# A change to a kernel

A Trainium2 kernel in Tile. Each change is traced through the code before it is run; then its result is given, and at the end why.

## The inputs

The reference program's inputs, by name, type and shape:

~~~text
x: float32 [6250, 128]
src: int32 [100000]
dst: int32 [100000]
edge_attr_16: float32 [100000, 16]
L0_gnn_Wk: float32 [128, 128]
L0_gnn_bk: float32 [128]
L0_gnn_Wq: float32 [128, 128]
L0_gnn_bq: float32 [128]
L0_gnn_Wv: float32 [128, 128]
L0_gnn_bv: float32 [128]
L0_gnn_Wa: float32 [128, 128]
L0_gnn_ba: float32 [128]
L0_gnn_rel_att: float32 [8, 16, 16]
L0_gnn_rel_msg: float32 [8, 16, 16]
L0_gnn_rel_pri: float32 [8]
L0_gnn_skip: float32 [1]
L1_gnn_We: float32 [16, 128]
L1_gnn_be: float32 [128]
L1_gnn_W1: float32 [4, 128, 128]
L1_gnn_b1: float32 [4, 128]
L1_gnn_W2: float32 [4, 128, 128]
L1_gnn_b2: float32 [4, 128]
L1_gnn_gamma: float32 [4, 128]
L1_gnn_beta: float32 [4, 128]
L2_gnn_W1: float32 [128, 128]
L2_gnn_b1: float32 [128]
L2_gnn_W2: float32 [128, 128]
L2_gnn_b2: float32 [128]
L3_gnn_W: float32 [128, 128]
L3_gnn_W_self: float32 [128, 128]
~~~

## The kernel

This version passes the check below. Parts that the changes do not touch are left out, as marked.

~~~python
from contextlib import ExitStack
import concourse.bass as bass
import concourse.tile as tile
from concourse import mybir
from concourse.masks import make_identity
from concourse._compat import with_exitstack
F32 = mybir.dt.float32
I32 = mybir.dt.int32
AF = mybir.ActivationFunctionType
ALU = mybir.AluOpType
AX = mybir.AxisListType
PSUM = bass.MemoryType.PSUM
DRAM = bass.MemoryType.DRAM
P = 128
N = 6250
E = 100000
D = 128
NB = 49
NFULL = N // P
NTAIL = N - NFULL * P
H = 8
DK = D // H
EC = 16
LAYERS = 4
# ... lines 25 to 34 left out
RW = 2 + EC
CW = D + H + 1
@with_exitstack
def general(ctx: ExitStack, tc: tile.TileContext, a: dict, out: bass.AP):
# ... lines 39 to 41 left out
    ident = const.tile([P, P], F32)
# ... lines 43 to 50 left out
        nc.sync.dma_start(t, bass.AP(tensor=v.tensor, offset=v.offset, ap=[[0, P], [1, n]]))
        return t
    x_sb = const.tile([P, NB, D], F32)
    h_sb = const.tile([P, NB, D], F32)
# ... lines 55 to 64 left out
    rec_d = dram.tile([NT * P, RW], I32, name="rec_d")
    rec_view = rec_d.rearrange("(p t) w -> p t w", t=NT)
# ... lines 67 to 72 left out
        with tc.tile_pool(name="sort", bufs=1) as sp, tc.tile_pool(name="sortw", bufs=3) as sw, \
# ... lines 74 to 162 left out
        with tc.tile_pool(name="slots", bufs=2) as sp:
# ... lines 164 to 175 left out
        st = pool.tile([P, 6], F32, name="bnst")
# ... lines 177 to 185 left out
        for c0, c1 in CHUNKS:
# ... lines 187 to 192 left out
        pt = psum.tile([P, 4, P], F32, name="pt")
# ... lines 194 to 199 left out
        oh = pool.tile([P, Q, P], F32, name="oh")
# ... lines 201 to 213 left out
        before = users.setdefault(engine.engine, [])
# ... lines 215 to 221 left out
        ps = psum.tile([P, Q // G, w], F32, name="agg")
# ... lines 223 to 235 left out
        with tc.tile_pool(name="l0", bufs=1) as lp:
# ... lines 237 to 271 left out
                        pt = pp.tile([P, 4, P], F32, name="pt")
# ... lines 273 to 275 left out
                        pw = pp.tile([P, 3, D], F32, name="pq")
# ... lines 277 to 295 left out
                            pq = pp.tile([P, 3, D], F32, name="pq")
# ... lines 297 to 303 left out
                with tc.tile_pool(name="pa", bufs=3) as ep, \
# ... lines 305 to 316 left out
                        pq = pp.tile([P, Q, D], F32, name="pq")
# ... lines 318 to 403 left out
    acc = accp.tile([P, NB, D], F32)
    def layer1():
        pre = "L1_gnn_"
        with tc.tile_pool(name="l1", bufs=1) as lp:
# ... lines 408 to 432 left out
                    pt = pp.tile([P, 4, P], F32, name="pt")
# ... lines 434 to 451 left out
                        ev = ep.tile([P, Q, D], F32, name="ev")
# ... lines 453 to 499 left out
        with tc.tile_pool(name=name, bufs=3) as ep, \
# ... lines 501 to 507 left out
        with tc.tile_pool(name="l2", bufs=1) as lp:
# ... lines 509 to 544 left out
    def layer3():
        pre = "L3_gnn_"
        with tc.tile_pool(name="l3", bufs=1) as lp:
# ... lines 548 to 551 left out
            with tc.tile_pool(name="l3d", bufs=3) as dp, \
                    tc.tile_pool(name="l3dp", bufs=2, space=PSUM) as pp:
# ... lines 554 to 569 left out
F16 = mybir.dt.float16
BF16 = mybir.dt.bfloat16
T = 784
G4 = 4
NG4 = T // G4
GE = G4 * P
EP = T * P
NN = NB * P
W = 96
WMAX = NN - W
PB = 16
PN = PB * P
NQ = PB * NB
HP = 7
NH = NQ // HP
SC = 456
SE = SC * P
SK = 19
TB = 440
GB = TB // G4
NTB = T - TB
DUMP = NQ * P
CT = 14
CE = CT * P
# ... lines 594 to 602 stand in the diff
# ... lines 603 to 610 left out
def fast(ctx: ExitStack, tc: tile.TileContext, a: dict, out: bass.AP, bad):
    nc = tc.nc
    const = ctx.enter_context(tc.tile_pool(name="f_const", bufs=1))
    dram = ctx.enter_context(tc.tile_pool(name="f_dram", bufs=1, space=DRAM))
    row = lambda ap: ap.rearrange("(o e) -> o e", o=1)
    ident = const.tile([P, P], F32, name="ident")
# ... lines 617 to 623 left out
    ident_h = const.tile([P, P], F16, name="ident_h")
    nc.vector.tensor_copy(ident_h, ident)
    col_h = const.tile([P, P], F16, name="col_h")
    nc.vector.tensor_copy(col_h, col)
    ones_h = const.tile([P, 1], F16, name="ones_h")
# ... lines 629 to 635 left out
        nc.sync.dma_start(t, bass.AP(tensor=v.tensor, offset=v.offset, ap=[[0, P], [1, n]]))
# ... lines 637 to 641 left out
    w2_i = const.tile([1, NG4], I32, name="w2_i")
    wd_i = const.tile([1, NG4], I32, name="wd_i")
    ld_all = const.tile([P, NQ], F32, name="ld_all")
# ... lines 645 to 651 left out
    rec_d = dram.tile([DUMP + SE, RW], F32, name="rec_d")
    rec_view = rec_d[:DUMP, :].rearrange("(l q) w -> l q w", q=NQ)
    ohs_d = dram.tile([P, NQ, P], F16, name="ohs_d")
    a_d = dram.tile([P, NQ, P], F16, name="a_d")
    ea_d = dram.tile([P, NQ, D], F32, name="ea_d")
# ... lines 657 to 659 left out
    def windows(engine, table, top, g):
# ... lines 661 to 663 left out
        before = users.setdefault(engine.engine, [])
        if len(before) < 8:
            return load()
        with tc.issue_after(before[-8]):
            return load()
# ... lines 669 to 676 stand in the diff
                self.ws = windows(self.engine, self.table, self.top, self.at * 4)
            return self.ws[g % 4]
    def block_stats(pool, src, b):
        st = pool.tile([P, 6], F32, name="bnst", bufs=4)
# ... lines 681 to 690 left out
    def load_edges(psum):
        with tc.tile_pool(name="f_ld", bufs=1) as lp:
# ... lines 693 to 708 left out
            for ap, o in ((srcp[:], tmp), (dstp[OFF:OFF + EP], dstf)):
                raw = lp.tile([TR, T // TR, P], I32, name="raw", bufs=2)
                nc.sync.dma_start(raw, ap.rearrange("(k q e) -> q k e", q=TR, e=P))
                rf = lp.tile([TR, T // TR, P], F32, name="rf", bufs=2)
# ... lines 713 to 719 stand in the diff
                                   pt[:, :n, :TR])
# ... lines 721 to 724 left out
            w_b = lp.tile([P, NG4], F32, name="w_b")
            nc.vector.tensor_scalar(w_b, w0, float(WMAX), None, op0=ALU.min)
            nc.vector.tensor_copy(w_i, w_b[0:1, :])
            nc.vector.tensor_scalar(wd_i, w_b[0:1, :], float(DEGB), float(-DEGB), op0=ALU.max,
                                    op1=ALU.add)
# ... lines 730 to 737 stand in the diff
            HG = NG4 // 2
            rr = lp.tile([HG, 2, GE], I32, name="rr")
# ... lines 740 to 747 left out
    def conditions():
        dst = a["dst"]
        nc.vector.memset(bad, 0.0)
        with tc.tile_pool(name="f_cond", bufs=1) as pool:
# ... lines 752 to 779 left out
            b = pool.tile([1, 4], I32, name="fl_b")
            for i, e in enumerate((SE, TB * P - 1, TB * P)):
# ... lines 782 to 787 stand in the diff
                t2 = pool.tile([LAYERS, D], F32, name="fl2_" + n)
                nc.vector.tensor_scalar(t2, t, -1.0, None, op0=ALU.mult)
                nc.vector.tensor_tensor(t, t, t2, ALU.max)
                m = pool.tile([LAYERS, 2], F32, name="fl_m" + n)
                nc.vector.tensor_reduce(m[:, 0:1], t, AX.X, ALU.max)
# ... lines 793 to 807 stand in the diff
            tq = sp.tile([P, SC], F32, name="tq")
            ok = sp.tile([P, SC], F32, name="ok")
            with tc.tile_pool(name="f_key", bufs=1) as kp:
# ... lines 811 to 838 left out
            key_d = dram.tile([SC, P], F16, name="key_d")
# ... lines 840 to 846 stand in the diff
                nc.scalar.copy(r, pt[:QT])
                nc.sync.dma_start(o.rearrange("(k q) e -> q k e", q=QT), r)
            before = sp.tile([P, P], F16, name="before")
            nc.vector.tensor_scalar(before, col, rowi, None, op0=ALU.is_lt)
            ohb = sp.tile([P, SC, PB], F16, name="ohb")
            cum = sp.tile([NB, PB, SC + 1], F16, name="cum")
            with tc.tile_pool(name="f_hist", bufs=1) as hp:
# ... lines 854 to 863 left out
                    ph = psum.tile([P, SK, PB], F32, name="pq")
# ... lines 865 to 869 left out
                zero = hp.tile([NB, SC + 1], F16, name="zero")
                nc.vector.memset(zero, 0.0)
# ... lines 872 to 884 stand in the diff
                sr = sp.tile([NB, n], F16, name="sr")
                nc.sync.dma_start(sr, bass.AP(tensor=sb_d.tensor, offset=sb_d.offset + c * P,
# ... lines 887 to 891 left out
                pb = psum.tile([P, SK, PB], F32, name="pq")
# ... lines 893 to 909 left out
                nc.vector.scalar_tensor_tensor(rank, rank, float(NQ), tq[:, cs], op0=ALU.mult,
                                               op1=ALU.add)
# ... lines 912 to 929 stand in the diff
        for j in range(HP):
            nc.sync.dma_start(we[j * EC:(j + 1) * EC, j, :], a["L1_gnn_We"])
        be = a["L1_gnn_be"]
        nc.sync.dma_start(we[HP * EC:, :, :],
                          bass.AP(tensor=be.tensor, offset=be.offset, ap=[[0, 1], [0, HP], [1, D]]))
# ... lines 935 to 946 stand in the diff
        K = HP * EC
# ... lines 948 to 993 stand in the diff
        for z in zs:
            nc.vector.memset(z, 0.0)
# ... lines 996 to 1002 stand in the diff
                              eav[t * P:(t + n) * P, :].rearrange("(t e) c -> e t c", e=P))
            if n < HP:
                nc.vector.memset(z[:, n * EC:K], 0.0)
                nc.sync.dma_start(z[:E - full * P, n * EC:(n + 1) * EC], eav[full * P:, :])
# ... lines 1007 to 1012 stand in the diff
        q_tab = dram.tile([NN, D], F32, name="q_tab")
        v_d = dram.tile([P, T, D], F32, name="v_d")
        with tc.tile_pool(name="f_l0", bufs=1) as lp, \
                tc.tile_pool(name="f_w0", bufs=3) as wk, \
                tc.tile_pool(name="f_p0", bufs=2, space=PSUM) as psum:
            load_edges(psum)
            wa = lp.tile([P, D], F32, name="wa")
            with tc.tile_pool(name="f_l0w", bufs=1) as wp:
# ... lines 1021 to 1032 left out
                for i, (w, r) in enumerate((("k", "rel_att"), ("v", "rel_msg"))):
# ... lines 1034 to 1038 left out
                    w0 = wp.tile([P, D], F32, name=f"w0{w}")
# ... lines 1040 to 1046 stand in the diff
                    pw = psum.tile([P, 4, P], F32, name="pq")
# ... lines 1048 to 1060 left out
                for c0, c1 in CHUNKS4:
# ... lines 1062 to 1072 left out
                    hc = wp.tile([P, 4, D], F32, name="hc", bufs=2)
# ... lines 1074 to 1080 stand in the diff
                    nc.scalar.copy(hT[:, :n, :], pt[:, :n, :])
# ... lines 1082 to 1084 left out
                        pq = psum.tile([P, 3, D], F32, name="pq")
# ... lines 1086 to 1093 left out
                                                   op0=ALU.mult, op1=ALU.add)
# ... lines 1095 to 1101 stand in the diff
            win_v = Windows(nc.vector, w_i)
            held = {}
            def scores(g):
# ... lines 1105 to 1126 left out
                pq = psum.tile([P, G4, D], F32, name="pq")
# ... lines 1128 to 1133 left out
                while t < end:
# ... lines 1135 to 1138 left out
                    for k, (c0, c1) in enumerate(PARTS):
                        if c0 - 1 <= c <= c1:
# ... lines 1141 to 1147 stand in the diff
                nc.vector.tensor_scalar(shift[s], col, rowi, float(s), op0=ALU.subtract,
                                        op1=ALU.is_equal)
                none[s] = lp.tile([P, 1], F32, name="none" + nm)
                nc.vector.tensor_scalar(none[s], rowi, float(s % P), -BIG, op0=op, op1=ALU.mult)
            with tc.tile_pool(name="f_l0e", bufs=1) as l2:
# ... lines 1153 to 1155 left out
                degp = psum.tile([P, PB], F32, name="degp", bufs=1)
                def softmax(k, att):
                    c0, c1 = PARTS[k]
                    L = c1 - c0 + 2
                    M = L * H
# ... lines 1161 to 1164 left out
                    with tc.tile_pool(name=f"f_sm{k}", bufs=1) as sp:
# ... lines 1166 to 1173 left out
                        first, last = flag[:M, :CE], flag[:M, 1:]
                        f = f[:M, :CE]
                        s = sp.tile([P, CE], F32, name="s")[:M]
# ... lines 1177 to 1183 stand in the diff
                            nc.scalar.copy(s[:, i * P:(i + n) * P], pt[:M, :n, :])
                        def carried(o, flags, v, back, op0, op1, empty):
                            r = (lambda t: t[:, ::-1]) if back else (lambda t: t)
                            z = slice(0, K) if back else slice(CE - K, CE)
                            nc.vector.tensor_tensor_scan(r(o[:, z]), r(flags[:, z]), r(v[:, z]), empty,
# ... lines 1189 to 1195 stand in the diff
                                nc.vector.tensor_tensor(c[:M], pc[:M], none[by][:M], ALU.add)
# ... lines 1197 to 1207 left out
                        nc.vector.tensor_tensor(s, s, m, ALU.mult)
# ... lines 1209 to 1215 stand in the diff
                                nc.scalar.copy(att4[:, i + q, :, :],
                                               pt[:, q, H:M - H].rearrange("p (j h) -> p j h", h=H))
                def values(g, att, t):
                    v = l2.tile([P, G4, D], F32, name="v", bufs=3)
                    nc.sync.dma_start(v, v_d[:, g * G4:(g + 1) * G4, :])
                    v4 = v.rearrange("p t (h d) -> p (t h) d", h=H)
                    at = att[:, t:t + G4, :].rearrange("p t h -> p (t h)")
                    nc.vector.tensor_tensor(v4, v4, at[:, :, None].to_broadcast([P, G4 * H, DK]),
                                            ALU.mult)
                    oh = l2.tile([P, G4, W], F32, name="oh", bufs=3)
# ... lines 1226 to 1251 stand in the diff
                    acc[:, b0 * P:b1 * P].rearrange("f (b l) -> f b l", l=P))
# ... lines 1253 to 1256 left out
                    po = psum.tile([P, 4, D], F32, name="pq")
# ... lines 1258 to 1263 left out
    layer0()
# ... lines 1265 to 1275 stand in the diff
        nc.vector.scalar_tensor_tensor(o[:, 1, c0:c1, :], src, XS, o[:, 0, c0:c1, :],
# ... lines 1277 to 1280 left out
    def natural_scatter(g, msg):
        oh = wk.tile([P, G4, W], F32, name="oh")
        t = (g - GB) * G4
        nc.vector.tensor_tensor(oh, col[:, None, :W].to_broadcast([P, G4, W]),
                                rel2[:, t:t + G4, None].to_broadcast([P, G4, W]), ALU.is_equal)
# ... lines 1286 to 1292 stand in the diff
        if edges:
            nc.sync.dma_start(t, en_d[:, (g - GB) * G4:(g - GB + 1) * G4, :])
        for j in range(G4):
            c = g * G4 + j
            off = bass.IndirectOffsetOnAxis(ap=src_row[:, c:c + 1], axis=0)
            if edges:
                nc.gpsimd.indirect_dma_start(out=t[:, j, :], out_offset=None, in_=tabs[i % 2][:],
                                             in_offset=off, compute_op=ALU.add)
            else:
                nc.gpsimd.indirect_dma_start(out=t[:, j, :], out_offset=None, in_=tabs[i % 2][:],
                                             in_offset=off)
# ... lines 1304 to 1320 stand in the diff
            if j >= len(pool_steps) or (i < len(pe_steps) and
                                        i * len(pool_steps) <= j * len(pe_steps)):
                pe_steps[i]()
                i += 1
# ... lines 1325 to 1331 stand in the diff
        with tc.tile_pool(name="f_l1", bufs=1) as lp:
# ... lines 1333 to 1336 left out
            b1 = lp.tile([P, LAYERS], F32, name="b1")
# ... lines 1338 to 1341 left out
            with tc.tile_pool(name="f_b2", bufs=1) as bp:
# ... lines 1343 to 1362 left out
                    publish(0, c0, c1)
# ... lines 1364 to 1370 stand in the diff
                                     start=True, stop=True)
                    dv = deg[:, bass.ds(win(g), W)]
                    used(nc.vector, nc.vector.tensor_tensor(dv, dv, ps[0:1, :], ALU.add))
                pd = psum.tile([P, 4, P], F32, name="pn")
                for b in range(PB, NB):
                    n0 = b * P - DEGB
                    nc.tensor.matmul(pd[:, 0, b:b + 1], deg[:, n0:n0 + P], one[0:1, :],
                                     start=True, stop=True)
                nc.vector.tensor_copy(dinv[:, PB:, 0], pd[:, 0, PB:NB])
                nc.vector.tensor_scalar(dinv, dinv, 1.0, None, op0=ALU.add)
# ... lines 1381 to 1391 stand in the diff
                    nc.tensor.matmul(p1[:, :n, :], w1[:, l, :], hT, start=True, stop=True)
                    s = wk.tile([P, 4, P], F32, name="sT")
                    nc.scalar.activation(s[:, :n, :], p1[:, :n, :], AF.Silu, bias=b1[:, l:l + 1])
                    p2 = psum.tile([P, 4, D], F32, name="pn")
                    for b in range(n):
                        nc.tensor.matmul(p2[:, b, :], ones3, b2[:, ls], start=True, stop=False)
                        nc.tensor.matmul(p2[:, b, :], s[:, b, :], w2[:, l, :],
                                         start=False, stop=True)
                    y = h_sb[:, c0:c1, :]
                    nc.vector.tensor_tensor(y, y, p2[:, :n, :], ALU.add)
                    for b in range(c0, c1):
                        block_stats(wk, h_sb[:, b, :], b)
                def finish(b0, b1_):
                    inverse_roots(b0, b1_)
                    for c0, c1 in chunks_of(b0, b1_):
                        n = c1 - c0
                        for b in range(c0, c1):
                            normalized(h_sb[:, b, :], h_sb[:, b, :], b)
                        hc = h_sb[:, c0:c1, :]
                        nc.vector.tensor_tensor(hc, hc, gamma[:, None, ls].to_broadcast([P, n, D]),
                                                ALU.mult)
                        nc.vector.tensor_tensor(hc, hc, beta[:, None, ls].to_broadcast([P, n, D]),
                                                ALU.add)
# ... lines 1415 to 1428 stand in the diff
                    nc.scalar.dma_start(ev, ea_d[:, q:q + HP, :])
                    oh = lp.tile([P, HP, P], F32, name="boh", bufs=2)
                    nc.vector.tensor_tensor(oh, col[:, None, :].to_broadcast([P, HP, P]),
                                            ld_all[:, q:q + HP, None].to_broadcast([P, HP, P]),
                                            ALU.is_equal)
                    for j, n in ((0, 4), (4, 3)):
                        pg = psum.tile([P, 4, D], F32, name="pg", bufs=3)
                        for i in range(n):
                            for k in range(2):
                                nc.tensor.matmul(pg[:, i, :], sT[:, j + i, :],
                                                 xs[l % 2][:, k, s0 + j + i, :], start=(k == 0),
                                                 stop=(k == 1))
                        nc.vector.tensor_tensor(ev[:, j:j + n, :], ev[:, j:j + n, :], pg[:, :n, :],
                                                ALU.add)
                    nc.scalar.activation(ev, ev, AF.Relu)
# ... lines 1444 to 1466 stand in the diff
                banks["agg"] = psum.tile([P, 4, P], F32, name="aggp", bufs=2)
                if loop:
                    for j in range(4):
                        nc.tensor.matmul(banks["agg"][:, j, :], h_sb[:, d + j, :], ident,
                                         start=(j == 0), stop=False)
            ab = ap.tile([P, 4, HP, P], F16, name="ab", bufs=3)
# ... lines 1473 to 1475 left out
                    nc.tensor.matmul(banks["agg"], xs[i % 2][:, k, s + j, :], ab[:, :, j, :],
                                     start=not loop and s + j + k == 0,
                                     stop=s + j == NB - 1 and k == 1)
            if s + HP == NB:
# ... lines 1480 to 1491 stand in the diff
# ... lines 1492 to 1500 left out
            top = lp.tile([P, NB], F32, name="top")
# ... lines 1502 to 1519 left out
                pc = psum.tile([P, 4, D], F32, name="pn")
# ... lines 1521 to 1551 left out
                pt = psum.tile([P, 4, P], F32, name="pn")
# ... lines 1553 to 1556 left out
                po = psum.tile([P, 4, D], F32, name="pn")
# ... lines 1558 to 1571 left out
    with tc.tile_pool(name="flag", bufs=1) as pool:
        bad = pool.tile([P, 16], F32, name="bad")
# ... lines 1574 to 1578 left out
        with tc.tile_pool(name="flag_p", bufs=1, space=PSUM) as pp:
# ... lines 1580 to 1610 left out
~~~

## The check

Each version is built for the chip and then run in the instruction-level simulator with its race detector on. The run must end, and the outputs must be finite and agree with the reference within bounds. A version can fail by a data race, a semaphore race, a deadlock, NaN or inf, wrong values, a read of memory that it has not written, or a refusal by the build. The simulator fills memory that was never written with NaN and refuses most reads of bytes that still belong to an earlier tile. Tile gives a tile its slot at its first write; tiles of one tag take their slots in the order in which the code first writes them, while other ready work may be reordered; a deadlock over slots is found when the kernel is built.

## Change 1, to the kernel above

~~~diff
--- before.py
+++ after.py
@@ -594,9 +594,12 @@
 NCH = T // CT
 PARTS = ((0, 14), (14, 28), (28, 42), (42, 56))
 CPM = 14
+G0 = 53
+SCATTER_RATE = 0.4
 OFF = CE + 1
 DPAD = OFF + EP + CE + 2
 GD = GB - 1
+SEGS = ((GB, 139, PB, 26), (139, 162, 24, 35), (162, 182, 33, 43), (182, NG4, 41, NB))
 DEGB = PN - P
 XS = 64.0
 XMAX = 1000.0
@@ -669,8 +672,8 @@
     def used(engine, i):
         users[engine.engine].append(i.ins)
     class Windows:
-        def __init__(self, engine, table, base=0):
-            self.engine, self.table, self.top, self.at = engine, table, WMAX - base, None
+        def __init__(self, engine, table, top=WMAX):
+            self.engine, self.table, self.top, self.at = engine, table, top, None
         def __call__(self, g):
             if g // 4 != self.at:
                 self.at = g // 4
@@ -713,7 +716,7 @@
                 nc.vector.tensor_copy(rf, raw)
                 for k in range(0, T // TR, 4):
                     n = min(4, T // TR - k)
-                    pt = psum.tile([P, 4, P], F32, name="pt")
+                    pt = psum.tile([P, 4, P], F32, name="pt", bufs=1)
                     for i in range(n):
                         nc.tensor.transpose(pt[:, i, :TR], rf[:, k + i, :], ident[:TR, :TR])
                     nc.scalar.copy(o[:, k * TR:(k + n) * TR].rearrange("p (k q) -> p k q", q=TR),
@@ -730,8 +733,11 @@
             by_group = lambda t: t.rearrange("p (g t) -> p g t", t=G4)
             nc.vector.tensor_tensor(by_group(rel), by_group(dstf),
                                     w_b[:, :, None].to_broadcast([P, NG4, G4]), ALU.subtract)
-            nc.vector.tensor_scalar(w_b, w_b, float(PN), None, op0=ALU.max)
-            nc.vector.tensor_scalar(w2_i, w_b[0:1, :], float(-PN), None, op0=ALU.add)
+            for g0, g1, b0, _ in SEGS:
+                wg = w_b[:, g0:g1]
+                nc.vector.tensor_scalar(wg, wg, float(b0 * P), None, op0=ALU.max)
+                nc.vector.tensor_scalar(w2_i[:, g0:g1], wg[0:1, :], float(-b0 * P), None,
+                                        op0=ALU.add)
             nc.vector.tensor_tensor(by_group(rel2), by_group(dstf[:, TB:]),
                                     w_b[:, GB:, None].to_broadcast([P, NG4 - GB, G4]),
                                     ALU.subtract)
@@ -782,6 +788,16 @@
                 nc.scalar.dma_start(b[:, i:i + 1], row(dst[e:e + 1]))
             for i, (v, op) in enumerate(((PN, ALU.is_lt), (PN, ALU.is_ge), (DEGB, ALU.is_lt))):
                 nc.vector.tensor_scalar(bad[0:1, 3 + i:4 + i], b[:, i:i + 1], float(v), None, op0=op)
+            sg = pool.tile([1, 2 * len(SEGS) - 2], I32, name="fl_s")
+            sf = pool.tile([1, 2 * len(SEGS) - 2], F32, name="fl_sf")
+            for i in range(1, len(SEGS)):
+                g0 = SEGS[i][0]
+                for k, (e, v, op) in enumerate(((g0 * GE - 1, SEGS[i - 1][3] * P, ALU.is_ge),
+                                                (g0 * GE, SEGS[i][2] * P, ALU.is_lt))):
+                    j = 2 * i - 2 + k
+                    nc.scalar.dma_start(sg[:, j:j + 1], row(dst[e:e + 1]))
+                    nc.vector.tensor_scalar(sf[:, j:j + 1], sg[:, j:j + 1], float(v), None, op0=op)
+            nc.vector.tensor_reduce(bad[0:1, 10:11], sf, AX.X, ALU.max)
             for i, n in enumerate(("gamma", "beta")):
                 t = pool.tile([LAYERS, D], F32, name="fl_" + n)
                 nc.scalar.dma_start(t, a["L1_gnn_" + n])
@@ -793,15 +809,20 @@
                 nc.vector.tensor_scalar(bad[:LAYERS, 6 + i:7 + i], m[:, 0:1],
                                         XMAX / 2 / (float(D) ** 0.5 if i == 0 else 1.0), None,
                                         op0=ALU.is_gt)
-    def sort_edges(psum):
-        with tc.tile_pool(name="f_sort", bufs=1) as sp:
+    class Sort:
+        def __init__(self, kept, sp, psum):
+            self.kept, self.sp, self.psum = kept, sp, psum
+            self.lanes = kept.tile([P, SC, 2], F32, name="lanes")
+            self.slot = kept.tile([P, SC], I32, name="slot")
+            self.last = None
+        def keys(self):
+            sp, psum, lanes = self.sp, self.psum, self.lanes
             NPAD = 56
             pad = sp.tile([P, NPAD, RW], F32, name="pad")
             nc.gpsimd.memset(pad, 0.0)
             nc.gpsimd.memset(pad[:, :, 1:2], -1.0)
             for c in range(0, NQ, NPAD):
                 nc.sync.dma_start(rec_view[:, c:c + NPAD, :], pad)
-            lanes = sp.tile([P, SC, 2], F32, name="lanes")
             key = sp.tile([P, SC], F32, name="key")
             sb = sp.tile([P, SC], F32, name="sb")
             blk_h = sp.tile([P, SC], F16, name="blk_h")
@@ -840,7 +861,7 @@
             sb_d = dram.tile([SC, P], F16, name="sb_d")
             QT = SC // 4
             for t, o in ((sb, sb_d), (key, key_d)):
-                pt = psum.tile([P, 4, P], F32, name="pt")
+                pt = psum.tile([P, 4, P], F32, name="pt", bufs=1)
                 for i in range(4):
                     nc.tensor.transpose(pt[:QT, i, :], t[:, i * QT:(i + 1) * QT], ident)
                 r = sp.tile([QT, 4, P], F16, name="keyrow", bufs=2)
@@ -872,13 +893,19 @@
                 for b in range(PB):
                     nc.vector.tensor_tensor_scan(cum[:, b, :], cum[:, b, :], zero, 0.0,
                                                  ALU.add, ALU.max)
+            self.key, self.tq, self.ok, self.cum, self.ohb, self.before = key, tq, ok, cum, ohb, before
+            self.key_d, self.sb_d = key_d, sb_d
             most = sp.tile([NB, 1], F32, name="most")
             nc.vector.tensor_reduce(most, cum[:, :, SC], AX.X, ALU.max)
             nc.vector.tensor_scalar(bad[:NB, 8:9], most, float(P), None, op0=ALU.is_gt)
+        def ranks(self):
+            sp, psum, slot = self.sp, self.psum, self.slot
+            key, tq, ok, cum, ohb, before = (self.key, self.tq, self.ok, self.cum, self.ohb,
+                                             self.before)
+            key_d, sb_d = self.key_d, self.sb_d
             dump = sp.tile([P, SC], F32, name="dump")
             nc.gpsimd.iota(dump, pattern=[[1, SC]], base=DUMP, channel_multiplier=SC,
                            allow_small_or_imprecise_dtypes=True)
-            slot = sp.tile([P, SC], I32, name="slot")
             for c in range(0, SC, SK):
                 cs = slice(c, c + SK)
                 n = SK * P
@@ -912,18 +939,20 @@
                 nc.vector.tensor_tensor(rank, rank, dump[:, cs], ALU.subtract)
                 nc.vector.tensor_tensor(rank, rank, good, ALU.mult)
                 nc.vector.tensor_tensor(slot[:, cs], rank, dump[:, cs], ALU.add)
-            eav = a["edge_attr_16"][:SE, :].rearrange("(p t) w -> p t w", t=SC)
-            for t in range(SC):
-                if t % SK == 0:
-                    rec = sp.tile([P, SK, RW], F32, name="rec", bufs=6)
-                    nc.scalar.dma_start(rec[:, :, 2:], eav[:, t:t + SK, :])
-                    nc.scalar.copy(rec[:, :, :2], lanes[:, t:t + SK, :])
+        def scatter(self, c):
+            rec = self.kept.tile([P, SK, RW], F32, name="rec", bufs=5)
+            nc.scalar.dma_start(rec[:, :, 2:], a["edge_attr_16"][:SE, :].rearrange(
+                "(p t) w -> p t w", t=SC)[:, c:c + SK, :])
+            nc.scalar.copy(rec[:, :, :2], self.lanes[:, c:c + SK, :])
+            for t in range(SK):
                 st = nc.gpsimd.indirect_dma_start(
-                    out=rec_d[:], out_offset=bass.IndirectOffsetOnAxis(ap=slot[:, t:t + 1], axis=0),
-                    in_=rec[:, t % SK, :], in_offset=None)
-                if t:
+                    out=rec_d[:], out_offset=bass.IndirectOffsetOnAxis(
+                        ap=self.slot[:, c + t:c + t + 1], axis=0),
+                    in_=rec[:, t, :], in_offset=None)
+                if self.last is not None:
                     tc.declare_no_dep(st.ins, group="slots", reason="every edge has its own slot")
                 tc.add_to_no_dep_group("slots", st.ins)
+                self.last = st
     def edge_weights(pool):
         we = pool.tile([HP * EC + 1, HP, D], F32, name="we")
         nc.vector.memset(we, 0.0)
@@ -935,12 +964,12 @@
         return we
     def embedded(pool, psum, z, we, o):
         K = HP * EC + 1
-        pt = psum.tile([P, 4, P], F32, name="pt")
-        nc.tensor.transpose(pt[:K, 0, :], z, ident)
+        pt = psum.tile([P, P], F32, name="pz", tag="ps", bufs=1)
+        nc.tensor.transpose(pt[:K, :], z, ident)
         zT = pool.tile([K, P], F32, name="zT", bufs=2)
-        nc.scalar.copy(zT, pt[:K, 0, :])
+        nc.scalar.copy(zT, pt[:K, :])
         for j, n in ((0, 4), (4, 3)):
-            pe = psum.tile([P, 4, D], F32, name="pq")
+            pe = psum.tile([P, 4, D], F32, name="pe", bufs=1)
             nc.tensor.matmul(pe[:, :n, :], zT, we[:, j:j + n, :], start=True, stop=True)
             nc.scalar.activation(o[:, j:j + n, :], pe[:, :n, :], AF.Silu)
     def bucket_setup(pool, psum, we, degp):
@@ -948,46 +977,50 @@
         zs = [pool.tile([P, K + 1], F32, name=f"z{i}") for i in range(2)]
         for z in zs:
             nc.vector.memset(z[:, K:], 1.0)
-        for b in range(PB):
+        held = {}
+        def step(b, s):
             q0 = b * NB
-            r = pool.tile([P, NB, RW], F32, name="r", bufs=2)
-            nc.sync.dma_start(r, rec_view[:, q0:q0 + NB, :])
-            nc.vector.tensor_copy(ld_all[:, q0:q0 + NB], r[:, :, 1])
-            l_h = pool.tile([P, NB, 2], F16, name="l_h", bufs=2)
-            nc.vector.tensor_copy(l_h, r[:, :, :2])
-            for s in range(0, NB, HP):
-                q = q0 + s
-                oh = []
-                for i, nm in ((0, "so"), (1, "do")):
-                    t = pool.tile([P, HP, P], F16, name=nm, bufs=2)
-                    nc.vector.tensor_tensor(t, col_h[:, None, :].to_broadcast([P, HP, P]),
-                                            l_h[:, s:s + HP, i:i + 1].to_broadcast([P, HP, P]),
-                                            ALU.is_equal)
-                    oh.append(t)
-                so, do = oh
-                pt = psum.tile([P, HP, P], F16, name="pth", tag="pt")
-                for j in range(HP):
-                    nc.tensor.transpose(pt[:, j, :], so[:, j, :], ident_h)
-                sT = pool.tile([P, HP, P], F16, name="sT", bufs=2)
-                nc.scalar.activation(sT, pt, AF.Copy, scale=1.0 / XS)
-                nc.sync.dma_start(ohs_d[:, q:q + HP, :], sT)
-                an = pool.tile([P, HP, P], F16, name="an", bufs=2)
-                for j, n in ((0, 4), (4, 3)):
-                    pa = psum.tile([P, 4, P], F32, name="agg")
-                    for i in range(n):
-                        nc.tensor.matmul(pa[:, i, :], so[:, j + i, :], do[:, j + i, :],
-                                         start=True, stop=True)
-                    nc.scalar.activation(an[:, j:j + n, :], pa[:, :n, :], AF.Copy, scale=1.0 / XS)
-                nc.sync.dma_start(a_d[:, q:q + HP, :], an)
-                for j in range(HP):
-                    nc.tensor.matmul(degp[:, b:b + 1], do[:, j, :], ones_h, start=s + j == 0,
-                                     stop=s + j == NB - 1)
-                z = zs[q // HP % 2]
-                nc.vector.tensor_copy(z[:, :K].rearrange("p (t c) -> p t c", c=EC),
-                                      r[:, s:s + HP, 2:])
-                ev = pool.tile([P, HP, D], F32, name="ev", bufs=2)
-                embedded(pool, psum, z, we, ev)
-                nc.scalar.dma_start(ea_d[:, q:q + HP, :], ev)
+            if s == 0:
+                r = pool.tile([P, NB, RW], F32, name="r", bufs=2)
+                nc.sync.dma_start(r, rec_view[:, q0:q0 + NB, :])
+                nc.vector.tensor_copy(ld_all[:, q0:q0 + NB], r[:, :, 1])
+                l_h = pool.tile([P, NB, 2], F16, name="l_h", bufs=2)
+                nc.vector.tensor_copy(l_h, r[:, :, :2])
+                held["r"], held["l"] = r, l_h
+            r, l_h = held["r"], held["l"]
+            q = q0 + s
+            oh = []
+            for i, nm in ((0, "so"), (1, "do")):
+                t = pool.tile([P, HP, P], F16, name=nm, bufs=2)
+                nc.vector.tensor_tensor(t, col_h[:, None, :].to_broadcast([P, HP, P]),
+                                        l_h[:, s:s + HP, i:i + 1].to_broadcast([P, HP, P]),
+                                        ALU.is_equal)
+                oh.append(t)
+            so, do = oh
+            pt = psum.tile([P, HP, P], F16, name="pth", tag="ps", bufs=1)
+            for j in range(HP):
+                nc.tensor.transpose(pt[:, j, :], so[:, j, :], ident_h)
+            sT = pool.tile([P, HP, P], F16, name="sT", bufs=2)
+            nc.scalar.activation(sT, pt, AF.Copy, scale=1.0 / XS)
+            nc.sync.dma_start(ohs_d[:, q:q + HP, :], sT)
+            an = pool.tile([P, HP, P], F16, name="an", bufs=2)
+            for j, n in ((0, 4), (4, 3)):
+                pa = psum.tile([P, 4, P], F32, name="pa", bufs=1)
+                for i in range(n):
+                    nc.tensor.matmul(pa[:, i, :], so[:, j + i, :], do[:, j + i, :],
+                                     start=True, stop=True)
+                nc.scalar.activation(an[:, j:j + n, :], pa[:, :n, :], AF.Copy, scale=1.0 / XS)
+            nc.sync.dma_start(a_d[:, q:q + HP, :], an)
+            for j in range(HP):
+                nc.tensor.matmul(degp[:, b:b + 1], do[:, j, :], ones_h, start=s + j == 0,
+                                 stop=s + j == NB - 1)
+            z = zs[q // HP % 2]
+            nc.vector.tensor_copy(z[:, :K].rearrange("p (t c) -> p t c", c=EC),
+                                  r[:, s:s + HP, 2:])
+            ev = pool.tile([P, HP, D], F32, name="ev", bufs=2)
+            embedded(pool, psum, z, we, ev)
+            nc.scalar.dma_start(ea_d[:, q:q + HP, :], ev)
+        return [lambda b=b, s=s: step(b, s) for b in range(PB) for s in range(0, NB, HP)]
     def natural_setup(pool, psum, we):
         K = HP * EC
         zs = [pool.tile([P, K + 1], F32, name=f"zn{i}") for i in range(2)]
@@ -996,7 +1029,7 @@
             nc.vector.memset(z[:, K:], 1.0)
         eav = a["edge_attr_16"]
         full = E // P
-        for i, t in enumerate(list(range(TB, T - HP, HP)) + [T - HP]):
+        def step(i, t):
             z = zs[i % 2]
             n = min(HP, full - t)
             nc.sync.dma_start(z[:, :n * EC].rearrange("p (t c) -> p t c", c=EC),
@@ -1007,6 +1040,8 @@
             ev = pool.tile([P, HP, D], F32, name="ev", bufs=2)
             embedded(pool, psum, z, we, ev)
             nc.scalar.dma_start(en_d[:, t - TB:t - TB + HP, :], ev)
+        return [lambda i=i, t=t: step(i, t)
+                for i, t in enumerate(list(range(TB, T - HP, HP)) + [T - HP])]
     def layer0():
         pre = "L0_gnn_"
         kv_tab = dram.tile([NN, 2 * D], F32, name="kv_tab")
@@ -1040,7 +1075,7 @@
                     nc.sync.dma_start(w0, a[pre + "W" + w])
                     b0 = wp.tile([P, 1], F32, name=f"b0{w}")
                     nc.sync.dma_start(b0, a[pre + "b" + w].rearrange("(p o) -> p o", o=1))
-                    pt = psum.tile([P, 4, P], F32, name="pt")
+                    pt = psum.tile([P, 4, P], F32, name="pt", bufs=1)
                     nc.tensor.transpose(pt[:, 0, :], w0, ident)
                     w0t = wp.tile([P, D], F32, name=f"w0t{w}")
                     nc.scalar.copy(w0t, pt[:, 0, :])
@@ -1074,7 +1109,7 @@
                     for b in range(c0, c1):
                         normalized(hc[:, b - c0, :], xc[:, b - c0, :], b)
                     nc.scalar.activation(hc[:, :n, :], hc[:, :n, :], AF.Relu)
-                    pt = psum.tile([P, 4, P], F32, name="pt")
+                    pt = psum.tile([P, 4, P], F32, name="pt", bufs=1)
                     for b in range(n):
                         nc.tensor.transpose(pt[:, b, :], hc[:, b, :], ident)
                     hT = wp.tile([P, 4, P], F32, name="hT", bufs=2)
@@ -1095,7 +1130,6 @@
                     nc.vector.tensor_tensor(xc[:, :n, :], xc[:, :n, :],
                                             ba[:, None, :].to_broadcast([P, n, D]), ALU.add)
                     nc.sync.dma_start(xb_d[:, c0:c1, :], xc[:, :n, :])
-            conditions()
             scs = [lp.tile([P, CT, CPM + 2, H], F32, name=f"sc{i}") for i in range(2)]
             nc.vector.memset(scs[0][:, :, 0, :], 0.0)
             win_q = Windows(nc.sync, w_i)
@@ -1141,7 +1175,12 @@
                             nc.vector.tensor_reduce(scs[k % 2][:, i:i + n, c - c0 + 1, :], pd,
                                                     AX.X, ALU.add)
                     t += n
-            sort_edges(psum)
+            with tc.tile_pool(name="f_sort", bufs=1) as sp:
+                sort = Sort(lp, sp, psum)
+                sort.keys()
+                for g in range(G0):
+                    scores(g)
+                sort.ranks()
             shift, none = {}, {}
             for s, op, nm in ((H, ALU.is_lt, "u"), (-H, ALU.is_ge, "d")):
                 shift[s] = lp.tile([P, P], F32, name="shift" + nm)
@@ -1177,7 +1216,7 @@
                         m = sp.tile([P, CE], F32, name="m")[:M]
                         for i in range(0, CT, 4):
                             n = min(4, CT - i)
-                            pt = psum.tile([P, 4, P], F32, name="pt")
+                            pt = psum.tile([P, 4, P], F32, name="pt", bufs=1)
                             for q in range(n):
                                 nc.tensor.transpose(
                                     pt[:M, q, :], sc[:, i + q, :L, :].rearrange("p j h -> p (j h)"), ident)
@@ -1189,7 +1228,7 @@
                                                          op0, op1)
                             end = o[:, 0:1] if back else o[:, CE - 1:]
                             by = -H if back else H
-                            pc = psum.tile([P, 1], F32, name="misc", bufs=1)
+                            pc = psum.tile([P, 1], F32, name="pc", tag="pt", bufs=1)
                             nc.tensor.matmul(pc[:M], shift[by][:M, :M], end, start=True, stop=True)
                             c = sp.tile([P, 1], F32, name="c", bufs=2)
                             if op0 == ALU.add:
@@ -1209,7 +1248,7 @@
                         att4 = att[:, :(c1 - c0) * CT, :].rearrange("p (j i) h -> p i j h", i=CT)
                         for i in range(0, CT, 4):
                             n = min(4, CT - i)
-                            pt = psum.tile([P, 4, P], F32, name="pt")
+                            pt = psum.tile([P, 4, P], F32, name="pt", bufs=1)
                             for q in range(n):
                                 nc.tensor.transpose(pt[:, q, :M], s[:, (i + q) * P:(i + q + 1) * P],
                                                     ident[:M, :M])
@@ -1226,26 +1265,47 @@
                     nc.vector.tensor_tensor(oh, col[:, None, :W].to_broadcast([P, G4, W]),
                                             rel[:, g * G4:(g + 1) * G4, None].to_broadcast([P, G4, W]),
                                             ALU.is_equal)
-                    ps = psum.tile([P, W], F32, name="agg")
+                    ps = psum.tile([P, W], F32, name="agg", bufs=1)
                     for j in range(G4):
                         nc.tensor.matmul(ps, v[:, j, :], oh[:, j, :], start=(j == 0),
                                          stop=(j == G4 - 1))
                     av = acc[:, bass.ds(win_v(g), W)]
                     used(nc.vector, nc.vector.tensor_tensor(av, av, ps, ALU.add))
-                done = 0
                 with tc.tile_pool(name="f_set", bufs=1) as set_pool:
-                    for k, (c0, c1) in enumerate(PARTS):
-                        n = min(NG4, -(-((c1 + 1) * CT) // G4))
-                        for g in range(done, n):
-                            scores(g)
-                        done = n
-                        att = l2.tile([P, CPM * CT, H], F32, name="att", bufs=2)
-                        softmax(k, att)
-                        for g in range(c0 * CT // G4, c1 * CT // G4):
-                            values(g, att, g * G4 - c0 * CT)
-                        if k == 0:
-                            bucket_setup(set_pool, psum, we, degp)
-                            natural_setup(set_pool, psum, we)
+                    scatters = [lambda c=c: sort.scatter(c) for c in range(0, SC, SK)]
+                    setups = (bucket_setup(set_pool, psum, we, degp) +
+                              natural_setup(set_pool, psum, we))
+                    queue = []
+                    ready = {min(NG4, -(-((c1 + 1) * CT) // G4)) - 1: k
+                             for k, (_, c1) in enumerate(PARTS)}
+                    n_set, due = len(setups), 0.0
+                    def emit(g):
+                        if g in ready:
+                            k = ready[g]
+                            c0, c1 = PARTS[k]
+                            att = l2.tile([P, CPM * CT, H], F32, name="att", bufs=2)
+                            softmax(k, att)
+                            queue.extend((v, att, v * G4 - c0 * CT)
+                                         for v in range(c0 * CT // G4, c1 * CT // G4))
+                    emit(G0 - 1)
+                    for g in range(G0, NG4):
+                        scores(g)
+                        due += SCATTER_RATE
+                        while scatters and due >= 1:
+                            scatters.pop(0)()
+                            due -= 1
+                        if not scatters:
+                            for _ in range(-(-len(setups) // (NG4 - g))):
+                                setups.pop(0)()
+                        emit(g)
+                        for _ in range(2 if len(queue) > 49 else 1):
+                            if queue:
+                                values(*queue.pop(0))
+                    for st in setups:
+                        st()
+                    while queue:
+                        values(*queue.pop(0))
+                    conditions()
                 nc.vector.tensor_copy(dinv[:, :PB, 0], degp)
                 by_block = lambda b0, b1: (
                     acc[:, :PN].rearrange("f (l b) -> f b l", b=PB)[:, b0:b1, :] if b1 <= PB else
@@ -1265,11 +1325,13 @@
     res = ctx.enter_context(tc.tile_pool(name="f_res", bufs=1))
     wk = ctx.enter_context(tc.tile_pool(name="f_wk", bufs=2))
     psum = ctx.enter_context(tc.tile_pool(name="f_ps", bufs=2, space=PSUM))
-    acc = res.tile([P, NN - PN], F32, name="acc")
+    accs = [res.tile([P, (b1 - b0) * P + W], F32, name=f"acc{i}")
+            for i, (_, _, b0, b1) in enumerate(SEGS)]
+    segment_of = lambda g: [g0 <= g < g1 for g0, g1, _, _ in SEGS].index(True)
     h_sb = res.tile([P, NB, D], F32, name="h_sb")
     xs = [res.tile([P, 2, NB, D], F16, name=f"xs{i}") for i in range(2)]
     tabs = [dram.tile([NN, D], F32, name=f"x_tab{i}") for i in range(2)]
-    win_a = Windows(nc.vector, w2_i, PN)
+    win_a = Windows(nc.vector, w2_i)
     def split(o, src, c0, c1):
         n = c1 - c0
         nc.scalar.activation(o[:, 0, c0:c1, :], src, AF.Copy, scale=XS)
@@ -1286,7 +1348,10 @@
         ps = psum.tile([P, W], F32, name="agg", bufs=1)
         for j in range(G4):
             nc.tensor.matmul(ps, msg[:, j, :], oh[:, j, :], start=(j == 0), stop=(j == G4 - 1))
-        av = acc[:, bass.ds(win_a(g), W)]
+        k = segment_of(g)
+        top = (SEGS[k][3] - SEGS[k][2]) * P
+        av = accs[k][:, bass.ds(nc.s_assert_within(
+            win_a(g), 0, top, skip_runtime_bounds_check_because="else bad is set"), W)]
         used(nc.vector, nc.vector.tensor_tensor(av, av, ps, ALU.add))
     def natural_messages(i, g, edges):
         t = wk.tile([P, G4, D], F32, name="xg", bufs=6)
@@ -1304,17 +1369,31 @@
         if edges:
             nc.scalar.activation(t, t, AF.Relu)
         return t
-    def own(c0, c1, loop):
+    def clear():
+        for t in accs:
+            nc.any.memset(t, 0.0)
+    def segment_chunks(k):
+        b0 = SEGS[k][2]
+        b1 = NB if k == len(SEGS) - 1 else SEGS[k + 1][2]
+        return chunks_of(b0, b1)
+    def join(k):
+        if k:
+            n = (SEGS[k - 1][3] - SEGS[k][2]) * P
+            o = (SEGS[k][2] - SEGS[k - 1][2]) * P
+            nc.vector.tensor_tensor(accs[k][:, :n], accs[k][:, :n], accs[k - 1][:, o:o + n],
+                                    ALU.add)
+    def own(k, c0, c1, loop):
         n = c1 - c0
-        av = acc[:, c0 * P - PN:c1 * P - PN].rearrange("f (b l) -> f b l", l=P)
+        b0 = SEGS[k][2]
+        av = accs[k][:, (c0 - b0) * P:(c1 - b0) * P].rearrange("f (b l) -> f b l", l=P)
+        if not loop:
+            return av
         t = wk.tile([P, 4, P], F32, name="aT")
-        if loop:
-            pt = psum.tile([P, 4, P], F32, name="pn")
-            for b in range(n):
-                nc.tensor.transpose(pt[:, b, :], h_sb[:, c0 + b, :], ident)
-            nc.vector.tensor_tensor(t[:, :n, :], pt[:, :n, :], av, ALU.add)
-            return t[:, :n, :]
-        return av
+        pt = psum.tile([P, 4, P], F32, name="pn")
+        for b in range(n):
+            nc.tensor.transpose(pt[:, b, :], h_sb[:, c0 + b, :], ident)
+        nc.vector.tensor_tensor(t[:, :n, :], pt[:, :n, :], av, ALU.add)
+        return t[:, :n, :]
     def interleaved(pe_steps, pool_steps):
         i = j = 0
         while i < len(pe_steps) or j < len(pool_steps):
@@ -1325,7 +1404,7 @@
             else:
                 pool_steps[j]()
                 j += 1
-    BATCHES = ((0, 4), (4, 8), (8, 12), (12, 16), (16, 32), (32, 49))
+    BATCHES = ((0, 4), (4, 8), (8, 12), (12, 16), (16, 24), (24, 33), (33, 41), (41, NB))
     chunks_of = lambda b0, b1: [(c, min(c + 4, b1)) for c in range(b0, b1, 4)]
     def layer1():
         pre = "L1_gnn_"
@@ -1364,7 +1443,7 @@
             def degrees():
                 deg = lp.tile([1, NN - DEGB], F32, name="deg")
                 nc.vector.memset(deg, 0.0)
-                win = Windows(nc.vector, wd_i, DEGB)
+                win = Windows(nc.vector, wd_i, WMAX - DEGB)
                 for g in range(GD, NG4):
                     ps = psum.tile([P, W], F32, name="agg", bufs=1)
                     nc.tensor.matmul(ps[0:1, :], cnts[:, g - GD:g - GD + 1], ident[:W, :W],
@@ -1381,11 +1460,9 @@
                 nc.scalar.activation(dinv, dinv, AF.Sqrt)
                 nc.vector.reciprocal(dinv, dinv)
             for l in range(LAYERS):
-                if l == LAYERS - 1:
-                    degrees()
                 ls = slice(l * D, (l + 1) * D)
                 last = l == LAYERS - 1
-                nc.vector.memset(acc, 0.0)
+                clear()
                 def update(c0, c1, hT):
                     n = c1 - c0
                     p1 = psum.tile([P, 4, P], F32, name="pn")
@@ -1415,14 +1492,15 @@
                         if not last:
                             publish(l + 1, c0, c1)
                 banks = {}
-                def bucket_step(h):
-                    q = h * HP
-                    b, s0 = q // NB, q % NB
-                    if b % 4 == 0 and s0 == 0:
+                def bucket_step(b, s0):
+                    q = b * NB + s0
+                    j0 = b % 4
+                    if j0 == 0 and s0 == 0:
                         banks["agg"] = psum.tile([P, 4, P], F32, name="aggp", bufs=2)
-                    ab = banks["agg"][:, b % 4, :]
-                    if s0 == 0:
-                        nc.tensor.matmul(ab, h_sb[:, b, :], ident, start=True, stop=False)
+                        for i in range(4):
+                            nc.tensor.matmul(banks["agg"][:, i, :], h_sb[:, b + i, :], ident,
+                                             start=(i == 0), stop=False)
+                    ab = banks["agg"][:, j0, :]
                     sT = lp.tile([P, HP, P], F16, name="bsT", bufs=4)
                     nc.sync.dma_start(sT, ohs_d[:, q:q + HP, :])
                     ev = lp.tile([P, HP, D], F32, name="bev", bufs=4)
@@ -1444,23 +1522,27 @@
                     for i in range(HP):
                         nc.tensor.matmul(ab, ev[:, i, :], oh[:, i, :], start=False,
                                          stop=s0 + i == NB - 1)
-                    if b % 4 == 3 and s0 + HP == NB:
+                    if j0 == 3 and s0 + HP == NB:
                         hT = wk.tile([P, 4, P], F32, name="aT")
                         nc.scalar.copy(hT, banks["agg"])
                         update(b - 3, b + 1, hT)
                         finish(b - 3, b + 1)
-                interleaved([lambda h=h: bucket_step(h) for h in range(NH)],
-                            [lambda g=g: natural_scatter(g, natural_messages(l, g, True))
-                             for g in range(GB, NG4)])
-                for b0, b1_ in BATCHES:
-                    if b0 < PB:
-                        continue
-                    for c0, c1 in chunks_of(b0, b1_):
-                        update(c0, c1, own(c0, c1, True))
-                    finish(b0, b1_)
+                def natural_step(g):
+                    natural_scatter(g, natural_messages(l, g, True))
+                    k = segment_of(g)
+                    if g == SEGS[k][1] - 1:
+                        join(k)
+                        for c0, c1 in segment_chunks(k):
+                            update(c0, c1, own(k, c0, c1, True))
+                        finish(segment_chunks(k)[0][0], segment_chunks(k)[-1][1])
+                interleaved([lambda b=b, s0=s0: bucket_step(b, s0) for b4 in range(0, PB, 4)
+                             for s0 in range(0, NB, HP) for b in range(b4, b4 + 4)],
+                            [lambda g=g: natural_step(g) for g in range(GB, NG4)])
+                if l == LAYERS - 2:
+                    degrees()
     layer1()
     def plain_sums(ap, i, loop, update):
-        nc.vector.memset(acc, 0.0)
+        clear()
         banks = {}
         def dense_step(d, s):
             if s == 0:
@@ -1480,12 +1562,16 @@
                 aT = wk.tile([P, 4, P], F32, name="aT")
                 nc.scalar.copy(aT, banks["agg"])
                 update(d, d + 4, aT)
+        def natural_step(g):
+            natural_scatter(g, natural_messages(i, g, False))
+            k = segment_of(g)
+            if g == SEGS[k][1] - 1:
+                join(k)
+                for c0, c1 in segment_chunks(k):
+                    update(c0, c1, own(k, c0, c1, loop))
         interleaved([lambda d=d, s=s: dense_step(d, s) for d in range(0, PB, 4)
                      for s in range(0, NB, HP)],
-                    [lambda g=g: natural_scatter(g, natural_messages(i, g, False))
-                     for g in range(GB, NG4)])
-        for c0, c1 in chunks_of(PB, NB):
-            update(c0, c1, own(c0, c1, loop))
+                    [lambda g=g: natural_step(g) for g in range(GB, NG4)])
     def layers23():
         with tc.tile_pool(name="f_l2", bufs=1) as lp:
             x_sb = lp.tile([P, NB, D], F32, name="x_sb")
~~~

### Trace

1. The diff, in order.
 - Constants: `G0`, `SCATTER_RATE`, `SEGS` = (110,139,16,26), (139,162,24,35), (162,182,33,43), (182,196,41,49).
 - `Windows`: the third argument becomes `top`.
 - `load_edges`: `pt` gets `bufs=1`; `w_b` and `w2_i` are written per segment.
 - `conditions`: new `sg`, `sf` and `bad[0:1, 10:11]`.
 - `Sort` class: `lanes`, `slot` and `rec` (5 buffers) move to `lp`; keys, ranks and scatter are split.
 - `embedded`, `bucket_setup`, `natural_setup`: the two setups become step lists; PSUM tags `ps`, `pa`, `pe`.
 - `layer0`: `conditions()` moves to the end; scores, scatters, setups and values are interleaved; `pc` shares tag `pt`; `agg` has one buffer.
 - Later layers: `accs` replaces `acc`; `clear`, `join`, `own`, `segment_chunks`; new order of bucket steps; `degrees()` moves.

2. PSUM of layer 0. Does it exceed eight banks? Printed tags are `pt` 1, `pq` 2, `agg` 1, `degp` 1, `ps` 1, `pa` 1, `pe` 1, which is 8. `pth` is 7·128·2 = 1792 B, within a 2 KiB bank. `misc` is gone from the printed lines. This fits.

3. Scores before softmax. `ready` keys: ceil(15·14/4)−1 = 52, ceil(29·14/4)−1 = 101, 150, and 195. `G0 - 1` is 52, so `emit(52)` finds part 0. Part 2 reuses `scs[0]` from c = 27, t = 378, g = 94, after softmax(0) at 52. Part 3 reuses `scs[1]` from t = 574, g = 143, after softmax(1) at 101. The order is sound.

4. `att` has two buffers; can part 2's first write precede part 0's last reader in the code? At 52 the queue holds 49. Trips 53 to 100 take 48, leaving 1. At 101 it grows to 50 and two are taken, so part 0 is finished. Trips 102 to 149 empty the other 48. At 150 part 2 begins with both earlier parts done. At 195 part 3 takes part 1's slot, long finished. No slot cycle.

5. Scatters and setups. There are 24 scatters at 0.4 per trip, done near g = 112. Setups number 112 + 50 = 162 and are spread by the ceiling of length over `NG4 - g`; at g = 195 the divisor is 1 and all go. `pop(0)` on an empty list is not reached. `slot`, `lanes` and `rec` live in `lp`, so closing `f_sort` does not take them. The first scatter keeps its dependence on the pad writes because `self.last` is None.

6. `conditions()` at the end. `nc.vector.memset(bad, 0.0)` now follows `bad[:NB, 8:9]` in `keys()`. That flag is erased. The effect appears only when a lane has more than P entries; otherwise the column is 0 either way. For a valid input this changes no value. `sf` columns j = 2i−2+k run over 0 to 5, all written before the reduce. The dst indices reach 93184, below 100000.

7. Are the segment constants plausible? The TB and SE flags put node 2048 between edges 56320 and 58368, so low nodes are dense. Segment 0 ends at edge 71168 with a block required in 24 to 26, and later boundaries at 33 to 35 and 41 to 43. The densities implied fall smoothly, so no contradiction appears. The data itself is not printed.

8. `accs` bounds. Sizes are 1376, 1504, 1376 and 1120 columns. A window at `top` = 1280 ends at 1376 for segment 0. `join(1)` reads `accs[0][:, 1024:1280]` into `accs[1][:, :256]`; `join(2)` reads 1152:1408 of 1504; `join(3)` reads 1024:1280 of 1376. Chunks cover 16–24, 24–33, 33–41, 41–49, matching `BATCHES`. All in range. Space grows 21504 − 16896 = 4608 B; the total cannot be formed.

9. Bucket accumulation. Four blocks share one bank `aggp`. `start=(i == 0)` on the first identity matmul clears the bank's bits. The Trainium skill's PSUM page says that clearing covers the whole 2 KiB bank on the written quadrants, and that later matmuls without it overwrite where bits are clear. The other three seeds overwrite, then all `ev` matmuls add with `start=False`. The old per-block start fired after earlier blocks were complete; the new interleaving has a single start per bank. On `start` alone, correct. PSUM there: `agg` 1, `aggp` 2, `pn` 2, `pg` 3, which is 8.

10. Early updates by `natural_step`. They alter `h_sb` blocks from 16 on, while bucket seeds read blocks below 16. Gathers read `tabs[l % 2]` by `tabs[i % 2]`, and `publish(l + 1, ...)` targets the next layer's table; its body is left out. `degrees()` at the end of l = 2 stands just before l = 3, where it stood before.

11. `w2_i`: who writes each column? The old line wrote `w2_i` in full from `w_b[0:1, :]`. The new loop writes `w2_i[:, g0:g1]` for 110:139, 139:162, 162:182, 182:196. Columns 0 to 109 lose their writer. Does anything read them? `win_a` is called first with g = `GB` = 440 // 4 = 110.
 In `Windows`, `self.at = g // 4` is 27 and `windows(self.engine, self.table, self.top, self.at * 4)` starts at column 108. `self.ws[g % 4]` takes index 2 for g = 110, so four entries 108 to 111 are loaded. Columns 108 and 109 are read and no printed line writes them.

12. Can another writer close this? `w2_i = const.tile([1, NG4], I32, name="w2_i")` is only a declaration. Lines 645 to 651 and the body of `windows` are left out, but the passing code had no need of a memset, since its full-row write covered everything. The tile is in `f_const`, so its bytes are not supplied by an earlier write of the same name. The loaded values 108 and 109 are never used as an offset, so no wrong window follows; the failure is the read itself, or the range check on the fill pattern as an integer, if `windows` keeps one. Compare `wd_i`: still written in full, so `GD` = 109 starting at 108 is safe, and `w_i` likewise.

13. Weighing. Steps 2 to 5, 8 and 10 close, and step 9 as to `start`. Step 6 is a lost flag, harmless on valid data. Step 11 occurs on every schedule, at the first `win_a(110)` of layer 1. The doubt is whether an integer register load of unwritten bytes is noticed when its value is unused. The forecast is a failure by reading `w2_i[:, 108:110]`, memory that was never written.

Verdict before the run: it reads memory that it has not written, or goes out of bounds (chance of passing: 36 in 100).

### Result

The version read memory that it had not written, or went out of bounds.

~~~text
RuntimeError: Attempt to read data for sbuf tensor w2_i_87 (id: 19) accessed memory that's partially uninitialized
~~~

## Why change 1 failed

Another version passed the same check. Against the failing version:

~~~diff
--- before.py
+++ after.py
@@ -733,6 +733,7 @@
             by_group = lambda t: t.rearrange("p (g t) -> p g t", t=G4)
             nc.vector.tensor_tensor(by_group(rel), by_group(dstf),
                                     w_b[:, :, None].to_broadcast([P, NG4, G4]), ALU.subtract)
+            nc.vector.memset(w2_i[:, :GB], 0)
             for g0, g1, b0, _ in SEGS:
                 wg = w_b[:, g0:g1]
                 nc.vector.tensor_scalar(wg, wg, float(b0 * P), None, op0=ALU.max)
@@ -1521,7 +1522,7 @@
                     nc.scalar.activation(ev, ev, AF.Relu)
                     for i in range(HP):
                         nc.tensor.matmul(ab, ev[:, i, :], oh[:, i, :], start=False,
-                                         stop=s0 + i == NB - 1)
+                                         stop=j0 == 3 and s0 + i == NB - 1)
                     if j0 == 3 and s0 + HP == NB:
                         hT = wk.tile([P, 4, P], F32, name="aT")
                         nc.scalar.copy(hT, banks["agg"])
~~~

The change replaced a full-row write, `nc.vector.tensor_scalar(w2_i, w_b[0:1, :], ...)`, by a loop over `SEGS` that writes `w2_i[:, g0:g1]`. The four ranges run from `GB` = 440 // 4 = 110 to `NG4` = 196, so columns 0 to 109 lose their only printed writer.

The reader is `win_a = Windows(nc.vector, w2_i)`. `Windows` fetches by fours: for g = 110, `self.at` is 27 and the fetch starts at `self.at * 4` = 108. Entries 108 and 109 were never written while 110 and 111 were, which fits "partially uninitialized". The message names the tensor `w2_i_87` but no instruction; the load behind the first `win_a(110)` is the likely one. In the passing kernel the full-row write covered the alignment to four.

The rule, that a read may not touch unwritten bytes, comes from the stated check and the message. `nc.vector.memset(w2_i[:, :GB], 0)` gives columns 0 to 109 defined values before the read, which cures it. The passing version also differs in `stop=j0 == 3 and s0 + i == NB - 1`; that line does not touch `w2_i`, the message does not concern it, and the run does not show whether it was needed.

Harm on a chip is not settled: `self.ws[g % 4]` takes indices 2 and 3 first, so the two stray values never become offsets, but the body of `windows`, which might check their range, is left out. Not run.

The trace in hindsight. Step 11 decided it: the lost writer, the start at column 108 and the stray pair 108 and 109 all hold on recount. That four entries are loaded leaned on the left-out body of `windows`; the message agrees.

Step 6 is false in "when a lane has more than P entries": `most` reduces `cum[:, :, SC]`, which holds `NB` by `PB` block-and-bucket totals. Its main point stands: the late `memset(bad, 0.0)` in `conditions()` erases `bad[:NB, 8:9]`. The passing version still has that lost flag.

The counts in steps 2 to 5 and 7 to 9 recount correctly. Step 10 left `publish` open as unprinted. The result settles step 13's doubt: the check reports the load although the values go unused.

To carry over. When a full-row write is narrowed to the index range in use, check every reader that fetches in aligned groups: the group holding the first used index may begin before the new range.
